# A change to a kernel

A Trainium2 kernel in raw Bass. Each change is traced through the code before it is run; then its result is given, and at the end why.

## The inputs

From the reference program:

~~~python
kernel_name = 'mk_adj_ffn_d2_adj_r2_b4b8c9'
~~~

The reference program's inputs, by name, type and shape:

~~~text
x: float32 [4096, 256]
adj: float32 [4096, 4096]
L0_gnn_W: float32 [256, 256]
L0_gnn_b: float32 [256]
L0_ffn_Wg: float32 [256, 8]
L0_ffn_bg: float32 [8]
L0_ffn_W1: float32 [8, 256, 1024]
L0_ffn_b1: float32 [8, 1024]
L0_ffn_W2: float32 [8, 1024, 256]
L0_ffn_b2: float32 [8, 256]
L1_gnn_W: float32 [256, 256]
L1_gnn_b: float32 [256]
~~~

## The kernel

This version passes the check below. Parts that the changes do not touch are left out, as marked.

~~~python
import concourse.bass as bass
from concourse import mybir
P = 128
T = 4096
NT = T // P
D = 256
DC = D // P
F = 1024
FC = F // P
E = 8
G = 8
NG = NT // G
SWEEP = 1024
NS = T // SWEEP
OT = SWEEP // P
JU = 4
NJG = NT // JU
SLOT = 256
# ... lines 19 to 21 left out
BLOCKS = 2 * MAX_PAIRS * SR
WS = 64.0
YS = 256.0
EPS = 1e-5
F32 = mybir.dt.float32
F16 = mybir.dt.float16
I32 = mybir.dt.int32
U8 = mybir.dt.uint8
# ... lines 30 to 32 left out
ds = bass.ds
UNITS = 2 * E * DC
W2_UNIT0 = E * DC
STAGES = 4
class Steps:
    def __init__(self, eng, sem, base=0):
        self.eng, self.sem, self.base, self.n = eng, sem, base, 0
    def did(self, ins):
        ins.then_inc(self.sem, 1)
        self.n += 1
    def wait(self):
        self.eng.wait_ge(self.sem, self.base + self.n)
    def link(self, ins):
        self.did(ins)
        self.wait()
def program(nc, x, adjT, W0, b0, Wg, bg, W1, b1t, W2, b2, WL, bL, identity, upper, out):
    adj8 = nc.dram_tensor("adj8", [NS, P, NT, SWEEP], U8, kind="Internal").ap()
    ln_rows = nc.dram_tensor("ln_rows", [T + P, 2 * D], F16, kind="Internal").ap()
    x_rows = nc.dram_tensor("x_rows", [T + P, D], F32, kind="Internal").ap()
    end = nc.sbuf_usable_end - 32
    bottom = -(-nc.sbuf_base // 64) * 64
    X_AT = (end - NT * D * 4) // 64 * 64
    W_AT = X_AT + NT * D * 4 - UNITS * 2 * 1024 * 2
    size = {F32: 4, F16: 2, I32: 4, U8: 1}
    class Region:
        def __init__(self, at, top):
            self.at, self.top = at, top
        def __call__(self, name, shape, dt):
            n = size[dt]
            for k in shape[1:]:
                n *= k
            t = nc.alloc_sbuf_tensor_at(name, shape, dt, offset=self.at)
            self.at += -(-n // 64) * 64
            assert self.at <= self.top, (name, self.at, self.top)
            return t
    keep = Region(bottom, W_AT)
    ident = keep("ident", [P, P], F32)
    ident16 = keep("ident16", [P, P], F16)
    before = keep("before", [P, P], F32)
    ones = keep("ones", [P, P], F32)
    zeros16 = keep("zeros16", [P, P], F16)
    b0_all = keep("b0_all", [P, D], F32)
    bL_all = keep("bL_all", [P, D], F32)
    bg_all = keep("bg_all", [P, E], F32)
    w0s = keep("w0s", [P, 2, DC, D], F16)
# ... lines 78 to 84 stand in the diff
    ve = keep("ve", [P, G], F32)
    std = keep("std", [P, G], F32)
    rstd = keep("rstd", [P, G], F32)
    nt1 = keep("nt1", [P, G], F32)
    nt2 = keep("nt2", [P, G], F32)
    degp = keep("degp", [P, NS, NT], F32)
    rdeg = keep("rdeg", [P, NT], F32)
    dinv = keep("dinv", [P, NT], F32)
    tokens = keep("tokens", [P, BLOCKS + 2 * SR], I32)
    gates = keep("gates", [P, BLOCKS], F32)
    table = keep("table", [P, 64], I32)
    xn = keep("xn", [P, 2, D], F32)
    WORK_AT = keep.at
# ... lines 98 to 106 stand in the diff
        if name not in sems:
            sems[name] = nc.alloc_semaphore(name)
        return sems[name]
    def norm_stats(v, st, tile, tag, turn):
        st.did(v.memset(carry[:, 0:1], 0.0))
        for b in range(G):
            st.did(v.bn_stats(stats[:, b, :], tile(b)))
        st.wait()
# ... lines 115 to 117 left out
        st.wait()
        v.tensor_scalar(ve[:, :], mv[:, :, 1], EPS, None, ALU.add).then_inc(sem(tag + "var_ready"), 1)
# ... lines 120 to 126 left out
    NORM_STEPS = 2 * G + 8
    V_NORM3 = NORM_STEPS + G + 28
    def norm_root(a, tag, turn):
        a.wait_ge(sem(tag + "var_ready"), turn + 1)
        a.activation(std[:, :], ve[:, :], ACT.Sqrt).then_inc(sem(tag + "std_ready"), 1)
    def transpose_tile(pe, src, dst):
        for c in range(DC):
            last = pe.transpose(dst[:, c * P:(c + 1) * P], src[:, c * P:(c + 1) * P], ident[:, :])
        return last
    def product(pe, dst, hi, lo, w):
        k = 0
        for c in range(DC):
            for left, right in ((hi, 0), (lo, 0), (hi, 1)):
# ... lines 140 to 157 stand in the diff
              (wg_sb[:, :, :], Wg.rearrange("(c p) n -> p c n", p=P)),
# ... lines 159 to 192 stand in the diff
            v.sem_inc(sem("adj_h_ready"), JU)
# ... lines 194 to 293 stand in the diff
            pe.sem_inc(sem("xT_ps_ready"), 2)
            pe.sem_inc(sem("hid_ps_ready"), 2)
# ... lines 296 to 337 stand in the diff
    second = w("second", [P, NT, E], F32)
    both = w("both", [P, NT, E], F32)
    rev = w("rev", [P, E], F32)
# ... lines 341 to 348 left out
    cnt = w("cnt", [P, NT], F32)
# ... lines 350 to 358 left out
    spare_i = w("spare_i", [P, 1], I32)
    spare = w("spare", [P, 1], F32)
# ... lines 361 to 367 stand in the diff
        return ap.unsqueeze(1).broadcast_to([P, NT, E])
    def over_experts(ap):
        return ap.unsqueeze(2).broadcast_to([P, NT, E])
# ... lines 371 to 380 stand in the diff
                            dst = dst.rearrange("p (f d) -> p f d", d=D)
                            src = src.rearrange("a p f d -> p (a f) d")
                        else:
                            src = src.rearrange("a p f -> p (a f)")
                        sp.dma_start(dst, src).then_inc(sem(f"unit_loaded{b}"), 16)
            for g in range(NG):
                mine_v = lambda rows: rows[g * G * P:(g + 1) * G * P, :].rearrange("(n p) d -> p n d", p=P)
                sp.wait_ge(sem("gn_ready"), 2 + (g + 1) * G)
# ... lines 389 to 419 stand in the diff
            st.link(v.tensor_tensor(col[3][:, :], dinv[:, :], dinv[:, :], ALU.mult))
            st.link(v.tensor_tensor(col[2][:, :], col[3][:, :], col[1][:, :], ALU.mult))
            st.link(v.tensor_scalar(col[3][:, :], col[2][:, :], -0.5, 1.5, ALU.mult, ALU.add))
# ... lines 423 to 425 left out
            per = NORM_STEPS
            with v.Fori(0, NG) as g:
                n = g * G
                st = Steps(v, sem("v_norm1"), g * per)
                v.wait_ge(sem("x1_ready"), n + G)
# ... lines 431 to 438 left out
                                        mv[:, k, 0:1], rstd[:, k:k + 1], ALU.subtract, ALU.mult).then_inc(sem("gn_ready"), 1)
# ... lines 440 to 504 left out
            with v.Fori(0, NT // 2) as h:
                for i in range(4):
# ... lines 507 to 510 left out
                    for k, factor in enumerate((number, wt[i % 2])):
                        last = v.tensor_scalar(blk_hot[i][:, k, :], count[:, 0:BLOCKS], blk[:, i % 2, ds(n, 1)],
                                               factor[:, ds(n, 1)], ALU.is_equal, ALU.mult)
                    last.then_inc(sem("blk_hot_ready"), 1)
# ... lines 515 to 523 left out
            st.did(v.tensor_copy(gates[:, :], pb[5][:, BLOCKS:2 * BLOCKS]))
            st.link(v.tensor_scalar(lack[:, :], pb[5][:, 0:BLOCKS], 0.0, spare[:, 0:1], ALU.is_equal, ALU.mult))
            st.link(v.tensor_tensor(lack[:, :], pb[5][:, 0:BLOCKS], lack[:, :], ALU.add))
# ... lines 527 to 539 stand in the diff
            a.sem_inc(sem("gT_ready"), 2)
            a.wait_ge(sem("cnt_ready"), 1)
            a.activation(col[2][:, :], col[1][:, :], ACT.Sqrt).then_inc(sem("cnt_root"), 1)
# ... lines 543 to 549 stand in the diff
                if g + 1 < NG:
                    means(g + 1)
                norm_root(a, "n1_", g)
                for k in range(G + 1):
                    if k < G:
                        a.wait_ge(sem("gn_ready"), n + k + 1 + 2)
                        a.copy(rows16[:, n + k, 0:D], xn[:, k % 2, :]).then_inc(sem("rows_hi_ready"), 1)
                    if k >= 1:
# ... lines 558 to 560 left out
                        a.copy(gT[:, q % 2, :], pb[q % 2][:, 0:D]).then_inc(sem("gT_ready"), 1)
# ... lines 562 to 575 stand in the diff
            pe.sem_inc(sem("gates_used"), 2)
            with pe.Fori(0, NG) as g:
                n = g * G
                for k in range(G + 1):
                    if k < G:
                        pe.wait_ge(sem("gn_ready"), n + k + 1 + 2)
                        pe.wait_ge(sem("gT_ready"), n + k + 1)
                        transpose_tile(pe, xn[:, k % 2, :], pb[k % 2]).then_inc(sem("gT_ps_ready"), 1)
                    if k >= 1:
                        q = k - 1
                        pe.wait_ge(sem("gT_ready"), n + q + 1 + 2)
                        for c in range(DC):
                            last = pe.matmul(pb[2][:, ds((n + q) * E, E)], gT[:, q % 2, c * P:(c + 1) * P], wg_sb[:, c, :],
# ... lines 589 to 599 left out
            with pe.Fori(0, NT // 2) as h:
                for i in range(4):
# ... lines 602 to 604 left out
                    pe.matmul(pb[5][:, 0:2 * BLOCKS], row_hot[i][:, :], blk_hot[i][:, :, :].rearrange("p k a -> p (k a)"),
                              start=False, stop=False, skip_group_check=True).then_inc(sem("inverse_used"), 1)
# ... lines 607 to 610 left out
    act_h = [w(f"act_h{i}", [P, 2, FC, SLOT], F16) for i in range(2)]
    y = [w(f"y{i}", [P, SR, D], F32) for i in range(2)]
    FQ = FC // 2
# ... lines 614 to 621 stand in the diff
            pool.sem_inc(sem("token_ready"), 1)
            pairs = pool.value_load(table[0:1, PAIRS_AT:PAIRS_AT + 1], min_val=1, max_val=MAX_PAIRS)
            def gather(s, i):
                pool.tensor_copy(token[i][:, :], tokens[:, ds(s * SR, SR)]).then_inc(sem("token_ready"), 1)
                pool.wait_ge(sem("token_ready"), s + 2)
                pool.sem_inc(sem("waited"), 1)
# ... lines 628 to 642 left out
                    pool.sem_inc(sem("waited"), 1)
# ... lines 644 to 647 left out
                        pool.sem_inc(sem("waited"), 1)
# ... lines 649 to 653 left out
        def _(pe):
# ... lines 655 to 657 left out
            def transposes(i):
                dst = pb[i][:, :].bitcast(F16).rearrange("p (h c n) -> p h c n", h=2, c=DC)
                for h in range(2):
                    for c in range(DC):
                        for r in range(SR):
                            last = pe.transpose(dst[:, h, c, r * P:(r + 1) * P],
                                                rows[i][:, r, h * D + c * P:h * D + (c + 1) * P], ident16[:, :])
                last.then_inc(sem("rT_ps_ready"), 1)
            pe.wait_ge(sem("rows_loaded0"), 16 * SR)
            transposes(0)
            with pe.Fori(0, pairs) as pr:
                for i in range(2):
# ... lines 670 to 672 left out
                    for q in range(FQ):
                        pe.wait_ge(sem("act_f_ready"), s * FQ + q + 1)
                        for k in range(2):
                            f = 2 * q + k
                            m = 0
# ... lines 678 to 684 stand in the diff
                    pe.wait_ge(sem(f"rows_loaded{1 - i}"), (pr + i) * (16 * SR) + 16 * SR)
# ... lines 686 to 688 left out
                    for q in range(FQ):
                        pe.wait_ge(sem("act_h_ready"), s * FQ + q + 1 + FQ)
                        for k in range(2):
                            f = 2 * q + k
                            for ah, wh in ((0, 0), (0, 1), (1, 0)):
                                for r in range(SR):
                                    last = pe.matmul(pb[6 + r][:, 0:D], act_h[i][:, ah, f, r * P:(r + 1) * P],
# ... lines 696 to 700 left out
        def _(a):
            a.sem_inc(sem("act_f_ready"), FQ)
            pairs = a.value_load(table[0:1, PAIRS_AT:PAIRS_AT + 1], min_val=1, max_val=MAX_PAIRS)
            with a.Fori(0, pairs) as pr:
                for i in range(2):
                    s = pr * 2 + i
                    e = a.value_load(table[0:1, ds(s, 1)], min_val=0, max_val=E - 1)
                    for q in range(FQ):
                        a.wait_ge(sem("act_ps_ready"), s * FQ + q + 1)
                        a.wait_ge(sem("act_h_ready"), s * FQ + q + 1)
                        for k in range(2):
                            last = a.activation(act_f[q][:, k, :], pb[2 + q][:, k * SLOT:(k + 1) * SLOT], ACT.Gelu,
                                                bias=b1_sb[:, ds(e * FC + (2 * q + k), 1)], scale=1.0 / WS)
                        last.then_inc(sem("act_f_ready"), 1)
        @block.vector
        def _(v):
            v.sem_inc(sem("rT_ready"), 1)
            v.sem_inc(sem("act_h_ready"), FQ)
            v.sem_inc(sem("y_taken"), 2)
            v.sem_inc(sem("y_scaled"), SR)
            pairs = v.value_load(table[0:1, PAIRS_AT:PAIRS_AT + 1], min_val=1, max_val=MAX_PAIRS)
# ... lines 722 to 727 stand in the diff
                for i in range(2):
                    s = pr * 2 + i
                    e = v.value_load(table[0:1, ds(s, 1)], min_val=0, max_val=E - 1)
                    v.wait_ge(sem("y_ps_ready"), s + 1)
                    for q in range(FQ):
                        v.wait_ge(sem("act_f_ready"), s * FQ + q + 1 + FQ)
                        hi = act_h[i][:, 0, 2 * q:2 * q + 2, :]
                        v.tensor_copy(hi, act_f[q][:, :, :]).then_inc(sem("act_hi_ready"), 1)
                        v.wait_ge(sem("act_hi_ready"), s * FQ + q + 1)
# ... lines 737 to 742 left out
                    for r in range(SR):
                        last = v.scalar_tensor_tensor(out=y_f[:, r, :], in0=pb[6 + r][:, 0:D], scalar=1.0 / WS,
# ... lines 745 to 755 left out
    AFTER_FEAT = w.at
    scale = nc.alloc_sbuf_tensor_at("scale", [P, G], F32, offset=AFTER_FEAT)
# ... lines 758 to 761 left out
        def _(sp):
            for g in range(NG):
                sp.dma_start(x_sb[:, g * G:(g + 1) * G, :], x_rows[g * G * P:(g + 1) * G * P, :].rearrange("(n p) d -> p n d", p=P)
                             ).then_inc(sem("x2_loaded"), 16)
                sp.wait_ge(sem("x2_loaded"), g * 16 + 16)
# ... lines 767 to 791 left out
        def _(a):
            a.sem_inc(sem("own_ready"), 2)
            with a.Fori(0, NG) as g:
                n = g * G
                norm_root(a, "n2_", g)
                for k in range(G):
                    a.wait_ge(sem("scaled_ready"), n + k + 1)
                    a.mul(feat[:, ds(n + k, 1), 0, :].rearrange("p a d -> p (a d)"), shift_f[:, k % 2, :], YS
                          ).then_inc(sem("feat_hi_ready"), 1)
                    a.activation(own[:, ds(n + k, 1), :].rearrange("p a d -> p (a d)"), shift_f[:, k % 2, :], ACT.Copy,
                                 scale=dinv[:, ds(n + k, 1)]).then_inc(sem("own_ready"), 1)
# ... lines 803 to 834 left out
    mine = lambda s: pb[4 * (s % 2):4 * (s % 2) + 4]
    other = lambda s: pb[4 * ((s + 1) % 2):4 * ((s + 1) % 2) + 4]
    with nc.Block() as block:
        @block.sync
        def _(sp):
            with sp.Fori(0, NS) as s:
                with sp.Fori(0, NJG // 2) as jp:
                    for i in range(2):
                        sp.wait_ge(sem("flags_ready"), ((s * (NJG // 2) + jp) * 2 + i) * JU + JU)
                        sp.dma_start(packed[i][:, :, :], adj8[ds(s, 1), :, ds((jp * 2 + i) * JU, JU), :].rearrange("a p j i -> p (a j) i")
                                     ).then_inc(sem(f"packed_loaded{i}"), 16)
            sp.wait_ge(sem("out_ready"), NG)
            sp.dma_start(out_v[:, (NG - 1) * G:, :], z[:, :, :]).then_inc(sem("last_stored"), 16)
            sp.wait_ge(sem("last_stored"), 16)
# ... lines 849 to 1004 left out
            def tile_sums(s, turn, jg, b):
                pe.wait_ge(sem("flags_ready"), turn * JU + b + 1 + 2 * JU)
                for i in range(OT):
                    for h in range(2):
                        last = pe.matmul(mine(s)[i // 2][:, (i % 2) * D:(i % 2 + 1) * D], flags[b][:, i * P:(i + 1) * P],
                                         feat[:, ds(jg * JU + b, 1), h, :].rearrange("p a d -> p (a d)"),
                                         start=False, stop=False, skip_group_check=True)
                last.then_inc(sem("flags_used"), 1)
# ... lines 1013 to 1076 left out
~~~

## The check

Each version is built for the chip and then run in the instruction-level simulator with its race detector on. The run must end, and the outputs must be finite and agree with the reference within bounds. A version can fail by a data race, a semaphore race, a deadlock, NaN or inf, wrong values, a read of memory that it has not written, or a refusal by the build. The simulator fills memory that was never written with NaN and refuses most reads of bytes that still belong to an earlier tile.

## Change 1, to the kernel above

~~~diff
--- before.py
+++ after.py
@@ -78,7 +78,6 @@
     wLs = keep("wLs", [P, 2, DC, D], F16)
     wg_sb = keep("wg_sb", [P, DC, E], F32)
     b1_sb = keep("b1_sb", [P, E * FC], F32)
-    b2_all = keep("b2_all", [P, E, D], F32)
     stats = keep("stats", [P, G, 6], F32)
     mv = keep("mv", [P, G, 2], F32)
     carry = keep("carry", [P, 2], F32)
@@ -98,9 +97,13 @@
     x_sb = Region(X_AT, end)("x_sb", [P, NT, D], F32)
     experts = Region(W_AT, end)("experts", [P, UNITS, 2, 1024], F16)
     work = Region(WORK_AT, W_AT)
-    agg = work("agg", [P, NT, D + 1], F32)
+    agg = work("agg", [P, NT, D], F32)
     rows16 = agg[:, :, :].bitcast(F16)
     AFTER_AGG = work.at
+    HALF_UNIT = 512
+    w1_flat = experts[:, 0:W2_UNIT0, :, :].rearrange("p u h (k f) -> p (u h k) f", f=HALF_UNIT)
+    def w1_part(half, h):
+        return w1_flat[:, ds(half * 2 + h, 1), :].rearrange("p a f -> p (a f)")
     pb = [nc.alloc_psum_tensor(f"bank{i}", [P, 512], F32) for i in range(8)]
     sems = {}
     def sem(name):
@@ -140,18 +143,25 @@
                 last = pe.matmul(dst[:, 0:D], left[:, c, :], w[:, right, c, :], start=(k == 0), stop=(k == 3 * DC - 1))
                 k += 1
         return last
-    w = Region(W_AT, X_AT)
-    hid_hi = w("hid_hi", [P, NT, D + 1], F16)
+    w = Region(W_AT + W2_UNIT0 * 4096, end)
+    hid_hi = w("hid_hi", [P, NT, D], F16)
     hid_lo = w("hid_lo", [P, NT, D], F16)
     adj_f = [w(f"adj_f{b}", [P, SWEEP], F32) for b in range(JU)]
     adj_h = [w(f"adj_h{b}", [P, SWEEP], F16) for b in range(JU)]
-    adj_b = [w(f"adj_b{b}", [P, SWEEP], U8) for b in range(JU)]
     w = Region(AFTER_AGG, W_AT)
+    adj_b = w("adj_b", [P, JU, SWEEP], U8)
+    seen = w("seen", [P, NS, SWEEP], F16)
     xT_hi = w("xT_hi", [P, 2, DC, P], F16)
     xT_lo = w("xT_lo", [P, 2, DC, P], F16)
     hid_f = w("hid_f", [P, 2, D], F32)
-    w_f = w("w_f", [P, 2, DC, D], F32)
     zrow = w("zrow", [P, 2 * D], F16)
+    ones16 = w("ones16", [P, 1], F16)
+    stats0 = w("stats0", [P, NT, 6], F32)
+    mv0 = w("mv0", [P, NT, 2], F32)
+    norm0 = [w(f"norm0{i}", [P, NT], F32) for i in range(5)]
+    half_f = w("half_f", [P, 2, DC, D], F32)
+    w_f = half_f
+    assert 2 * W2_UNIT0 == NS * NJG
     consts = [(ident[:, :], identity), (before[:, :], upper),
               (w_f[:, 0, :, :], W0.rearrange("(c p) n -> p c n", p=P)),
               (w_f[:, 1, :, :], WL.rearrange("(c p) n -> p c n", p=P)),
@@ -159,34 +169,55 @@
               (b0_all[:, :], b0.rearrange("(a n) -> a n", a=1).partition_broadcast(P)),
               (bL_all[:, :], bL.rearrange("(a n) -> a n", a=1).partition_broadcast(P)),
               (bg_all[:, :], bg.rearrange("(a n) -> a n", a=1).partition_broadcast(P)),
-              (b1_sb[:, :], b1t),
-              (b2_all[:, :, :].rearrange("p e n -> p (e n)"), b2.rearrange("(a e) n -> a (e n)", a=1).partition_broadcast(P))]
+              (b1_sb[:, :], b1t)]
     x_v = x.rearrange("(n p) d -> p n d", p=P)
     adj_v = adjT.rearrange("(j p) i -> j p i", p=P)
-    PROJ = G + 3
+    W1_half = W1.rearrange("e (c p) (h f) -> h (e c) p f", p=P, f=HALF_UNIT)
+    half_v = half_f[:, :, :, :].rearrange("p a c n -> p (a c n)")[:, 0:HALF_UNIT]
+    mine = lambda s: pb[4 * (s % 2):4 * (s % 2) + 4]
+    other = lambda s: pb[4 * ((s + 1) % 2):4 * ((s + 1) % 2) + 4]
+    COUNT_BANK = 0
+    assert NS % 2 == 0 and COUNT_BANK < 4
+    STEPS0 = JU + 3
     with nc.Block() as block:
         @block.sync
         def _(sp):
             for dst, src in consts:
                 sp.dma_start(dst, src).then_inc(sem("consts_loaded"), 16)
-            for g in range(NG):
-                sp.dma_start(x_sb[:, g * G:(g + 1) * G, :], x_v[:, g * G:(g + 1) * G, :]).then_inc(sem("x_loaded"), 16)
-                sp.wait_ge(sem("x_loaded"), g * 16 + 16)
-            with sp.Fori(0, NS) as s:
-                with sp.Fori(0, NJG) as jg:
-                    for b in range(JU):
-                        sp.wait_ge(sem("adj_h_ready"), s * NT + jg * JU + b + 1)
-                        sp.dma_start(adj_f[b][:, :], adj_v[ds(jg * JU + b, 1), :, ds(s * SWEEP, SWEEP)].rearrange("a p i -> p (a i)")
-                                     ).then_inc(sem(f"adj_f_full{b}"), 16)
+            with sp.Fori(0, 2) as h:
+                with sp.Fori(0, NS // 2) as k:
+                    with sp.Fori(0, NJG) as jg:
+                        for b in range(JU):
+                            sp.wait_ge(sem("adj_h_ready"), h * (NS // 2 * NT) + k * NT + jg * JU + b + 1)
+                            sp.dma_start(adj_f[b][:, :], adj_v[ds(jg * JU + b, 1), :, ds(h * (NS // 2 * SWEEP) + k * SWEEP, SWEEP)]
+                                         .rearrange("a p i -> p (a i)")).then_inc(sem(f"adj_f_full{b}"), 16)
+                        sp.wait_ge(sem("w1_lo"), h * (NS // 2 * NJG) + k * NJG + jg + 1)
+                        sp.dma_start(half_v, W1_half[ds(h, 1), ds(k * NJG + jg, 1)].rearrange("a b p f -> p (a b f)")
+                                     ).then_inc(sem("w1_loaded"), 16)
         @block.gpsimd
         def _(pool):
             pool.memset(zrow[:, :].bitcast(F32), 0.0).then_inc(sem("zrow_set"), 1)
             pool.memset(ones[:, :], 1.0).then_inc(sem("ones_set"), 1)
-            pool.memset(hid_hi[:, :, D:D + 1], 1.0).then_inc(sem("ones_set"), 1)
+            pool.memset(ones16[:, :], 1.0).then_inc(sem("ones_set"), 1)
             pool.memset(zeros16[:, :], 0.0).then_inc(sem("ones_set"), 1)
+            pool.memset(seen[:, :, :].bitcast(F32), 0.0).then_inc(sem("seen_ready"), 1)
             pool.wait_ge(sem("zrow_set"), 1)
             pool.dma_start(ln_rows[T:, :], zrow[:, 0:2 * D]).then_inc(sem("spare_zeroed"), 16)
             pool.dma_start(x_rows[T:, :], zrow[:, :].bitcast(F32)).then_inc(sem("spare_zeroed"), 16)
+            pool.sem_inc(sem("seen_ready"), JU - 1)
+            pool.wait_ge(sem("w_lo_ready"), 2)
+            pool.sem_inc(sem("w1_lo"), 1)
+            with pool.Fori(0, NS) as s:
+                with pool.Fori(0, NJG) as jg:
+                    for b in range(JU):
+                        q = s * NT + jg * JU + b
+                        total = seen[:, ds(s, 1), :].rearrange("p a i -> p (a i)")
+                        pool.wait_ge(sem("adj_h_ready"), q + 1 + JU)
+                        pool.wait_ge(sem("seen_ready"), q + JU)
+                        pool.tensor_tensor(total, total, adj_h[b][:, :], ALU.add).then_inc(sem("seen_ready"), 1)
+                    u = s * NJG + jg
+                    pool.wait_ge(sem("w1_hi"), u + 1)
+                    pool.tensor_tensor(w1_part(u, 1), half_v, w1_part(u, 0), ALU.subtract).then_inc(sem("w1_lo"), 1)
             pool.wait_ge(sem("spare_zeroed"), 32)
         @block.vector
         def _(v):
@@ -194,100 +225,138 @@
             v.sem_inc(sem("xT_lo_ready"), 2)
             v.sem_inc(sem("hid_f_ready"), 2)
             v.sem_inc(sem("hid_lo_ready"), 2)
-            st = Steps(v, sem("v_const"))
+            def flags_tile(s, turn, b):
+                q = turn * JU + b
+                v.wait_ge(sem(f"adj_f_full{b}"), turn * 16 + 16)
+                v.wait_ge(sem("adj_h_used"), q + 1)
+                v.wait_ge(sem("adj_b_ready"), q + 1)
+                v.wait_ge(sem("seen_ready"), q + 1)
+                v.tensor_scalar(adj_h[b][:, :], adj_f[b][:, :], 0.0, None, ALU.not_equal).then_inc(sem("adj_h_ready"), 1)
+            def hidden_step(n, k):
+                if k < JU:
+                    v.wait_ge(sem("xT_ps_ready"), n + k + 1)
+                    v.tensor_scalar(xn[:, k % 2, :], agg[:, ds(n + k, 1), :].rearrange("p a d -> p (a d)"),
+                                    mv0[:, ds(n + k, 1), 0:1].rearrange("p a d -> p (a d)"), norm0[1][:, ds(n + k, 1)],
+                                    ALU.subtract, ALU.mult).then_inc(sem("xn_ready"), 1)
+                if 0 <= k - 1 < JU:
+                    q = k - 1
+                    v.wait_ge(sem("xT_hi_ready"), n + q + 1)
+                    v.wait_ge(sem("hid_ps_ready"), n + q + 1)
+                    v.tensor_tensor(xT_lo[:, q % 2, :, :].rearrange("p c n -> p (c n)"), pb[4 + q % 2][:, 0:D],
+                                    xT_hi[:, q % 2, :, :].rearrange("p c n -> p (c n)"), ALU.subtract
+                                    ).then_inc(sem("xT_lo_ready"), 1)
+                if 0 <= k - 2 < JU:
+                    q = k - 2
+                    v.wait_ge(sem("hid_ps_ready"), n + q + 1 + 2)
+                    v.wait_ge(sem("hid_lo_ready"), n + q + 1)
+                    v.wait_ge(sem("hid_hi_ready"), n + q + 1)
+                    v.scalar_tensor_tensor(out=hid_f[:, q % 2, :], in0=pb[6 + q % 2][:, 0:D], scalar=1.0 / WS,
+                                           in1=b0_all[:, :], op0=ALU.mult, op1=ALU.add).then_inc(sem("hid_f_ready"), 1)
+                if 0 <= k - 3 < JU:
+                    q = k - 3
+                    v.wait_ge(sem("hid_hi_ready"), n + q + 1 + 2)
+                    v.tensor_tensor(hid_lo[:, ds(n + q, 1), :].rearrange("p a d -> p (a d)"), hid_f[:, q % 2, :],
+                                    hid_hi[:, ds(n + q, 1), :].rearrange("p a d -> p (a d)"), ALU.subtract
+                                    ).then_inc(sem("hid_lo_ready"), 1)
+            st = Steps(v, sem("v_norm0"))
+            var, r, t1, t2, root = norm0
+            for n in range(NT):
+                if n % G == 0:
+                    v.wait_ge(sem(f"x_loaded{n // G}"), 16)
+                    st.did(v.memset(carry[:, 0:1], 0.0))
+                st.did(v.bn_stats(stats0[:, n, :], agg[:, n, :]))
+                if n % G == G - 1:
+                    st.wait()
+            for n in range(NT):
+                st.did(v.bn_aggr(mv0[:, n, :], stats0[:, n, :]))
+            st.wait()
+            v.tensor_scalar(var[:, :], mv0[:, :, 1], EPS, None, ALU.add).then_inc(sem("n0_var_ready"), 1)
+            v.wait_ge(sem("n0_std_ready"), 1)
+            st.link(v.reciprocal(r[:, :], root[:, :]))
+            st.link(v.tensor_tensor(t1[:, :], r[:, :], r[:, :], ALU.mult))
+            st.link(v.tensor_tensor(t2[:, :], t1[:, :], var[:, :], ALU.mult))
+            st.link(v.tensor_scalar(t1[:, :], t2[:, :], -0.5, 1.5, ALU.mult, ALU.add))
+            st.link(v.tensor_tensor(t2[:, :], t1[:, :], r[:, :], ALU.mult))
+            st.link(v.tensor_copy(r[:, :], t2[:, :]))
             v.wait_ge(sem("consts_loaded"), 16 * len(consts))
             v.tensor_copy(ident16[:, :], ident[:, :]).then_inc(sem("ident16_ready"), 1)
-            v.wait_ge(sem("w_hi_ready"), 2)
             for k, ws in enumerate((w0s, wLs)):
-                last = v.scalar_tensor_tensor(out=ws[:, 1, :, :], in0=w_f[:, k, :, :], scalar=WS, in1=ws[:, 0, :, :],
-                                              op0=ALU.mult, op1=ALU.subtract)
-                last.then_inc(sem("w_lo_ready"), 1)
-            per = NORM_STEPS
-            with v.Fori(0, NG) as g:
-                st = Steps(v, sem("v_norm0"), g * per)
-                v.wait_ge(sem("x_loaded"), g * 16 + 16)
-                norm_stats(v, st, lambda b: x_sb[:, ds(g * G + b, 1), :].rearrange("p a d -> p (a d)"), "n0_", g)
-                assert st.n == per
-                for k in range(PROJ):
-                    n, b = g * G, k % 2
-                    if k < G:
-                        v.wait_ge(sem("xT_ps_ready"), n + k + 1)
-                        v.tensor_scalar(xn[:, b, :], x_sb[:, ds(n + k, 1), :].rearrange("p a d -> p (a d)"),
-                                        mv[:, k, 0:1], rstd[:, k:k + 1], ALU.subtract, ALU.mult).then_inc(sem("xn_ready"), 1)
-                    if 0 <= k - 1 < G:
-                        q = k - 1
-                        v.wait_ge(sem("xT_hi_ready"), n + q + 1)
-                        v.wait_ge(sem("hid_ps_ready"), n + q + 1)
-                        v.tensor_tensor(xT_lo[:, q % 2, :, :].rearrange("p c n -> p (c n)"), pb[q % 2][:, 0:D],
-                                        xT_hi[:, q % 2, :, :].rearrange("p c n -> p (c n)"), ALU.subtract
-                                        ).then_inc(sem("xT_lo_ready"), 1)
-                    if 0 <= k - 2 < G:
-                        q = k - 2
-                        v.wait_ge(sem("hid_ps_ready"), n + q + 1 + 2)
-                        v.wait_ge(sem("hid_lo_ready"), n + q + 1)
-                        v.wait_ge(sem("hid_hi_ready"), n + q + 1)
-                        v.scalar_tensor_tensor(out=hid_f[:, q % 2, :], in0=pb[2 + q % 2][:, 0:D], scalar=1.0 / WS,
-                                               in1=b0_all[:, :], op0=ALU.mult, op1=ALU.add).then_inc(sem("hid_f_ready"), 1)
-                    if 0 <= k - 3 < G:
-                        q = k - 3
-                        v.wait_ge(sem("hid_hi_ready"), n + q + 1 + 2)
-                        v.tensor_tensor(hid_lo[:, ds(n + q, 1), :].rearrange("p a d -> p (a d)"), hid_f[:, q % 2, :],
-                                        hid_hi[:, ds(n + q, 1), 0:D].rearrange("p a d -> p (a d)"), ALU.subtract
-                                        ).then_inc(sem("hid_lo_ready"), 1)
-            with v.Fori(0, NS) as s:
+                v.wait_ge(sem("w_hi_ready"), k + 1)
+                v.scalar_tensor_tensor(out=ws[:, 1, :, :], in0=w_f[:, k, :, :], scalar=WS, in1=ws[:, 0, :, :],
+                                       op0=ALU.mult, op1=ALU.subtract).then_inc(sem("w_lo_ready"), 1)
+            for k in range(STEPS0):
+                hidden_step(0, k)
+            with v.Fori(0, NJG - 1) as jg:
+                for k in range(STEPS0):
+                    if k < JU:
+                        flags_tile(0, jg, k)
+                    hidden_step((jg + 1) * JU, k)
+            for b in range(JU):
+                flags_tile(0, NJG - 1, b)
+            for s in range(1, NS):
                 with v.Fori(0, NJG) as jg:
                     for b in range(JU):
-                        q = s * NT + jg * JU + b
-                        v.wait_ge(sem(f"adj_f_full{b}"), (s * NJG + jg) * 16 + 16)
-                        v.wait_ge(sem("adj_h_used"), q + 1)
-                        v.wait_ge(sem("adj_b_ready"), q + 1)
-                        v.tensor_scalar(adj_h[b][:, :], adj_f[b][:, :], 0.0, None, ALU.not_equal
-                                        ).then_inc(sem("adj_h_ready"), 1)
+                        flags_tile(s, jg + s * NJG, b)
         @block.scalar
         def _(a):
             a.sem_inc(sem("adj_b_ready"), JU)
-            for b in range(JU):
-                a.sem_inc(sem(f"adj_b_stored{b}"), 16)
+            a.sem_inc(sem("adj_b_stored"), 16)
             a.sem_inc(sem("hid_hi_ready"), 2)
+            for g in range(NG):
+                a.dma_start(agg[:, g * G:(g + 1) * G, :], x_v[:, g * G:(g + 1) * G, :]).then_inc(sem(f"x_loaded{g}"), 16)
             a.wait_ge(sem("consts_loaded"), 16 * len(consts))
             for k, ws in enumerate((w0s, wLs)):
                 a.mul(ws[:, 0, :, :], w_f[:, k, :, :], WS).then_inc(sem("w_hi_ready"), 1)
-            with a.Fori(0, NG) as g:
-                norm_root(a, "n0_", g)
-                for k in range(PROJ):
-                    n = g * G
-                    if 0 <= k - 1 < G:
-                        q = k - 1
-                        a.wait_ge(sem("xT_ps_ready"), n + q + 1 + 2)
-                        a.wait_ge(sem("hid_ps_ready"), n + q + 1)
-                        a.copy(xT_hi[:, q % 2, :, :].rearrange("p c n -> p (c n)"), pb[q % 2][:, 0:D]
-                               ).then_inc(sem("xT_hi_ready"), 1)
-                    if 0 <= k - 2 < G:
-                        q = k - 2
-                        a.wait_ge(sem("hid_f_ready"), n + q + 1 + 2)
-                        a.copy(hid_hi[:, ds(n + q, 1), 0:D].rearrange("p a d -> p (a d)"), hid_f[:, q % 2, :]
-                               ).then_inc(sem("hid_hi_ready"), 1)
-            with a.Fori(0, NS) as s:
-                with a.Fori(0, NJG) as jg:
-                    for b in range(JU):
-                        q = s * NT + jg * JU + b
-                        a.wait_ge(sem("adj_h_ready"), q + 1 + JU)
-                        a.wait_ge(sem(f"adj_b_stored{b}"), (s * NJG + jg) * 16 + 16)
-                        a.activation(adj_b[b][:, :], adj_h[b][:, :], ACT.Copy,
-                                     accum_out=degp[:, ds(s, 1), ds(jg * JU + b, 1)].rearrange("p a j -> p (a j)")
-                                     ).then_inc(sem("adj_b_ready"), 1)
-                        a.wait_ge(sem("adj_b_ready"), q + 1 + JU)
-                        a.dma_start(adj8[ds(s, 1), :, ds(jg * JU + b, 1), :].rearrange("a p j i -> p (a j i)"),
-                                    adj_b[b][:, :]).then_inc(sem(f"adj_b_stored{b}"), 16)
-                for i in range(OT):
-                    if i < OT - 1:
-                        a.wait_ge(sem("sums_ready"), (s * NJG + NJG - 1) * (OT - 1) + i + 1)
-                    else:
-                        a.wait_ge(sem("adj_h_used"), s * NT + NT + JU)
-                    a.copy(agg[:, ds(s * OT + i, 1), :].rearrange("p a d -> p (a d)"), pb[i][:, 0:D + 1]
-                           ).then_inc(sem("sums_taken"), 1)
+            a.wait_ge(sem("n0_var_ready"), 1)
+            a.activation(norm0[4][:, :], norm0[0][:, :], ACT.Sqrt).then_inc(sem("n0_std_ready"), 1)
+            def pack(s, turn, jg, b):
+                q = turn * JU + b
+                a.wait_ge(sem("adj_h_ready"), q + 1 + JU)
+                if b == 0:
+                    a.wait_ge(sem("adj_b_stored"), turn * 16 + 16)
+                a.activation(adj_b[:, b, :], adj_h[b][:, :], ACT.Copy,
+                             accum_out=degp[:, s, ds(jg * JU + b, 1)]).then_inc(sem("adj_b_ready"), 1)
+            def end_turn(s, turn, jg):
+                a.wait_ge(sem("adj_b_ready"), turn * JU + JU + JU)
+                a.dma_start(adj8[s, :, ds(jg * JU, JU), :], adj_b[:, :, :]).then_inc(sem("adj_b_stored"), 16)
+                a.wait_ge(sem("w1_loaded"), turn * 16 + 16)
+                a.mul(half_v, half_v, WS).then_inc(sem("w1_scaled"), 1)
+                a.wait_ge(sem("w1_scaled"), turn + 1)
+                a.copy(w1_part(turn, 0), half_v).then_inc(sem("w1_hi"), 1)
+            def hidden_step(n, k):
+                if 0 <= k - 1 < JU:
+                    q = k - 1
+                    a.wait_ge(sem("xT_ps_ready"), n + q + 1 + 2)
+                    a.wait_ge(sem("hid_ps_ready"), n + q + 1)
+                    a.copy(xT_hi[:, q % 2, :, :].rearrange("p c n -> p (c n)"), pb[4 + q % 2][:, 0:D]
+                           ).then_inc(sem("xT_hi_ready"), 1)
+                if 0 <= k - 2 < JU:
+                    q = k - 2
+                    a.wait_ge(sem("hid_f_ready"), n + q + 1 + 2)
+                    a.copy(hid_hi[:, ds(n + q, 1), :].rearrange("p a d -> p (a d)"), hid_f[:, q % 2, :]
+                           ).then_inc(sem("hid_hi_ready"), 1)
+            for k in range(STEPS0):
+                hidden_step(0, k)
+            with a.Fori(0, NJG - 1) as jg:
+                for k in range(STEPS0):
+                    if k < JU:
+                        pack(0, jg, jg, k)
+                    hidden_step((jg + 1) * JU, k)
+                end_turn(0, jg, jg)
             for b in range(JU):
-                a.wait_ge(sem(f"adj_b_stored{b}"), 16 * NS * NJG + 16)
+                pack(0, NJG - 1, NJG - 1, b)
+            end_turn(0, NJG - 1, NJG - 1)
+            for s in range(NS):
+                if s:
+                    with a.Fori(0, NJG) as jg:
+                        for b in range(JU):
+                            pack(s, jg + s * NJG, jg, b)
+                        end_turn(s, jg + s * NJG, jg)
+                a.wait_ge(sem("adj_h_used"), (s + 1) * NT + JU)
+                for i in range(OT // 2):
+                    n = s * OT + 2 * i
+                    a.copy(agg[:, n:n + 2, :].rearrange("p a d -> p (a d)"), mine(s)[i][:, :]).then_inc(sem("sums_taken"), 1)
+            a.wait_ge(sem("adj_b_stored"), 16 * NS * NJG + 16)
         @block.tensor
         def _(pe):
             pe.sem_inc(sem("adj_h_used"), JU)
@@ -296,42 +365,59 @@
             pe.wait_ge(sem("consts_loaded"), 16 * len(consts))
             pe.wait_ge(sem("ones_set"), 3)
             pe.wait_ge(sem("w_lo_ready"), 2)
-            with pe.Fori(0, NG) as g:
-                for k in range(G + 1):
-                    n = g * G
-                    if k < G:
-                        pe.wait_ge(sem("xn_ready"), n + k + 1)
-                        pe.wait_ge(sem("xT_lo_ready"), n + k + 1)
-                        transpose_tile(pe, xn[:, k % 2, :], pb[k % 2]).then_inc(sem("xT_ps_ready"), 1)
-                    if k >= 1:
-                        q = k - 1
-                        pe.wait_ge(sem("xT_lo_ready"), n + q + 1 + 2)
-                        pe.wait_ge(sem("hid_f_ready"), n + q + 1)
-                        product(pe, pb[2 + q % 2], xT_hi[:, q % 2, :, :], xT_lo[:, q % 2, :, :], w0s
-                                ).then_inc(sem("hid_ps_ready"), 1)
+            def hidden_transpose(n, k):
+                pe.wait_ge(sem("xn_ready"), n + k + 1)
+                pe.wait_ge(sem("xT_lo_ready"), n + k + 1)
+                transpose_tile(pe, xn[:, k % 2, :], pb[4 + k % 2]).then_inc(sem("xT_ps_ready"), 1)
+            def hidden_product(n, q):
+                pe.wait_ge(sem("xT_lo_ready"), n + q + 1 + 2)
+                pe.wait_ge(sem("hid_f_ready"), n + q + 1)
+                product(pe, pb[6 + q % 2], xT_hi[:, q % 2, :, :], xT_lo[:, q % 2, :, :], w0s
+                        ).then_inc(sem("hid_ps_ready"), 1)
+            def tile_sums(s, turn, jg, b):
+                pe.wait_ge(sem("adj_h_ready"), turn * JU + b + 1 + JU)
+                for i in range(OT):
+                    for part in (hid_hi, hid_lo):
+                        last = pe.matmul(mine(s)[i // 2][:, (i % 2) * D:(i % 2 + 1) * D], adj_h[b][:, i * P:(i + 1) * P],
+                                         part[:, ds(jg * JU + b, 1), :].rearrange("p a d -> p (a d)"),
+                                         start=False, stop=False, skip_group_check=True)
+                last.then_inc(sem("adj_h_used"), 1)
+            def open_sums(s):
+                for bank in mine(s):
+                    pe.matmul(bank[:, :], zeros16[:, :], w0s[:, :, 0, :], start=True, stop=False, skip_group_check=True)
+            for k in range(JU + 1):
+                if k < JU:
+                    hidden_transpose(0, k)
+                if k:
+                    hidden_product(0, k - 1)
+            open_sums(0)
+            with pe.Fori(0, NJG - 1) as jg:
+                n = (jg + 1) * JU
+                pe.wait_ge(sem("hid_lo_ready"), jg * JU + JU + 2)
+                for b in range(JU):
+                    tile_sums(0, jg, jg, b)
+                    hidden_transpose(n, b)
+                    if b:
+                        hidden_product(n, b - 1)
+                hidden_product(n, JU - 1)
             pe.wait_ge(sem("hid_lo_ready"), NT + 2)
-            pe.sem_inc(sem("sums_taken"), OT)
-            with pe.Fori(0, NS) as s:
-                for i in range(OT):
-                    pe.wait_ge(sem("sums_taken"), s * OT + i + 1)
-                    pe.matmul(pb[i][:, 0:D + 1], zeros16[:, :], hid_hi[:, 0, :], start=True, stop=False, skip_group_check=True)
+            for b in range(JU):
+                tile_sums(0, NJG - 1, NJG - 1, b)
+            for s in range(1, NS):
+                if s >= 2:
+                    pe.wait_ge(sem("sums_taken"), (s - 1) * (OT // 2))
+                open_sums(s)
                 with pe.Fori(0, NJG) as jg:
                     for b in range(JU):
-                        q = s * NT + jg * JU + b
-                        pe.wait_ge(sem("adj_h_ready"), q + 1 + JU)
-                        for i in range(OT):
-                            block_T = adj_h[b][:, i * P:(i + 1) * P]
-                            pe.matmul(pb[i][:, 0:D + 1], block_T, hid_hi[:, ds(jg * JU + b, 1), :].rearrange("p a d -> p (a d)"),
-                                      start=False, stop=False, skip_group_check=True)
-                            last = pe.matmul(pb[i][:, 0:D], block_T, hid_lo[:, ds(jg * JU + b, 1), :].rearrange("p a d -> p (a d)"),
-                                             start=False, stop=(b == JU - 1), skip_group_check=True)
-                            if b == JU - 1 and i < OT - 1:
-                                last.then_inc(sem("sums_ready"), 1)
-                        last.then_inc(sem("adj_h_used"), 1)
+                        tile_sums(s, jg + s * NJG, jg, b)
+            pe.wait_ge(sem("sums_taken"), (NS - 1) * (OT // 2))
+            pe.wait_ge(sem("seen_ready"), NS * NT + JU)
+            for n in range(NT):
+                pe.matmul(pb[COUNT_BANK][:, n:n + 1], seen[:, n // OT, (n % OT) * P:(n % OT + 1) * P], ones16[:, :],
+                          start=True, stop=True)
     w = Region(AFTER_AGG, W_AT)
     stage = [w(f"stage{b}", [P, 1024], F32) for b in range(STAGES)]
     gT = w("gT", [P, 2, D], F32)
-    w = Region(W_AT + W2_UNIT0 * 4096, X_AT)
     score = w("score", [P, NT, E], F32)
     key = w("key", [P, NT, E], F32)
     first = w("first", [P, NT, E], F32)
@@ -361,7 +447,6 @@
     row_hot = [w(f"row_hot{i}", [P, P], F32) for i in range(4)]
     blk_hot = [w(f"blk_hot{i}", [P, 2, BLOCKS], F32) for i in range(4)]
     lack = w("lack", [P, BLOCKS], F32)
-    W1_u = W1.rearrange("e (c p) f -> (e c) p f", p=P)
     W2_u = W2.rearrange("e (h f p) d -> (e h) p f d", p=P, f=FC // 2)
     PAIRS_AT = 2 * MAX_PAIRS
     def over_tiles(ap):
@@ -371,10 +456,12 @@
     with nc.Block() as block:
         @block.sync
         def _(sp):
-            def load_units(part, view, n):
+            for g in range(NG):
+                sp.dma_start(x_sb[:, g * G:(g + 1) * G, :], x_v[:, g * G:(g + 1) * G, :]).then_inc(sem(f"x_again{g}"), 16)
+            def load_units(view, n):
                 with sp.Fori(0, n // STAGES) as turn:
                     for b in range(STAGES):
-                        sp.wait_ge(sem("unit_lo"), part + turn * STAGES + b + 1)
+                        sp.wait_ge(sem("unit_lo"), turn * STAGES + b + 1)
                         dst = stage[b][:, :]
                         src = view[ds(turn * STAGES + b, 1)]
                         if len(src.shape) == 4:
@@ -389,31 +476,36 @@
                 sp.dma_start(mine_v(x_rows), x_sb[:, g * G:(g + 1) * G, :]).then_inc(sem("x1_stored"), 16)
                 sp.wait_ge(sem("rows_lo_ready"), 2 + (g + 1) * G)
                 sp.dma_start(mine_v(ln_rows), rows16[:, g * G:(g + 1) * G, 0:2 * D]).then_inc(sem("ln_stored"), 16)
-            load_units(0, W1_u, W2_UNIT0)
-            load_units(W2_UNIT0, W2_u, UNITS - W2_UNIT0)
+            load_units(W2_u, UNITS - W2_UNIT0)
             sp.wait_ge(sem("x1_stored"), 16 * NG)
             sp.wait_ge(sem("ln_stored"), 16 * NG)
         @block.gpsimd
         def _(pool):
+            pool.sem_inc(sem("unit_lo"), STAGES)
             pool.iota(slots_i[:, :], [[1, 2 * MAX_PAIRS]], base=0, channel_multiplier=0).then_inc(sem("slots_ready"), 1)
             pool.iota(number_i[:, :], [[P, NT]], base=1, channel_multiplier=1).then_inc(sem("slots_ready"), 1)
             pool.iota(count_i[:, :], [[1, P]], base=0, channel_multiplier=0).then_inc(sem("slots_ready"), 1)
             pool.iota(spare_i[:, :], [[1, 1]], base=T + 1, channel_multiplier=1).then_inc(sem("slots_ready"), 1)
-            with pool.Fori(0, NG) as g:
-                for b in range(G):
-                    tile = x_sb[:, ds(g * G + b, 1), :].rearrange("p a d -> p (a d)")
-                    pool.wait_ge(sem("mean_ready"), g * G + b + 1)
-                    pool.tensor_tensor(tile, tile, agg[:, ds(g * G + b, 1), 0:D].rearrange("p a d -> p (a d)"), ALU.add
-                                       ).then_inc(sem("x1_ready"), 1)
+            for g in range(NG):
+                pool.wait_ge(sem(f"x_again{g}"), 16)
+                for n in range(g * G, (g + 1) * G):
+                    pool.wait_ge(sem("mean_ready"), n + 1)
+                    pool.tensor_tensor(x_sb[:, n, :], x_sb[:, n, :], agg[:, n, :], ALU.add).then_inc(sem("x1_ready"), 1)
+            with pool.Fori(0, (UNITS - W2_UNIT0) // STAGES) as turn:
+                for b in range(STAGES):
+                    u = turn * STAGES + b
+                    pool.wait_ge(sem("unit_hi"), u + 1)
+                    pool.tensor_tensor(experts[:, ds(u + W2_UNIT0, 1), 1, :].rearrange("p a f -> p (a f)"), stage[b][:, :],
+                                       experts[:, ds(u + W2_UNIT0, 1), 0, :].rearrange("p a f -> p (a f)"), ALU.subtract
+                                       ).then_inc(sem("unit_lo"), 1)
         @block.vector
         def _(v):
             v.sem_inc(sem("gn_ready"), 2)
             v.sem_inc(sem("rows_lo_ready"), 2)
-            v.sem_inc(sem("unit_lo"), STAGES)
             st = Steps(v, sem("v_deg"))
             st.link(v.tensor_reduce(col[0][:, :], degp[:, :, :].rearrange("p s j -> p j s"), AX, ALU.add))
             v.reciprocal(rdeg[:, :], col[0][:, :]).then_inc(sem("rdeg_ready"), 1)
-            st.link(v.tensor_scalar(cnt[:, :], agg[:, :, D], 1.0, None, ALU.add))
+            st.link(v.tensor_scalar(cnt[:, :], pb[COUNT_BANK][:, 0:NT], 1.0, None, ALU.add))
             v.tensor_scalar(col[1][:, :], cnt[:, :], 1e-30, None, ALU.max).then_inc(sem("cnt_ready"), 1)
             v.wait_ge(sem("cnt_root"), 1)
             st.link(v.reciprocal(dinv[:, :], col[2][:, :]))
@@ -527,13 +619,6 @@
             st.did(v.tensor_scalar(tokens[:, 0:BLOCKS], lack[:, :], -1.0, None, ALU.add))
             st.link(v.tensor_scalar(tokens[:, BLOCKS:BLOCKS + 2 * SR], spare[:, 0:1].broadcast_to([P, 2 * SR]), -1.0, None, ALU.add))
             v.sem_inc(sem("routing_done"), 1)
-            with v.Fori(0, UNITS // STAGES) as turn:
-                for b in range(STAGES):
-                    u = turn * STAGES
-                    v.wait_ge(sem("unit_hi"), u + b + 1)
-                    v.scalar_tensor_tensor(out=experts[:, ds(u + b, 1), 1, :].rearrange("p a f -> p (a f)"), in0=stage[b][:, :],
-                                           scalar=WS, in1=experts[:, ds(u + b, 1), 0, :].rearrange("p a f -> p (a f)"),
-                                           op0=ALU.mult, op1=ALU.subtract).then_inc(sem("unit_lo"), 1)
         @block.scalar
         def _(a):
             a.sem_inc(sem("rows_hi_ready"), 2)
@@ -543,7 +628,7 @@
             a.wait_ge(sem("rdeg_ready"), 1)
             def means(g):
                 for n in range(g * G, (g + 1) * G):
-                    a.activation(agg[:, n, 0:D], agg[:, n, 0:D], ACT.Copy, scale=rdeg[:, n:n + 1]).then_inc(sem("mean_ready"), 1)
+                    a.activation(agg[:, n, :], agg[:, n, :], ACT.Copy, scale=rdeg[:, n:n + 1]).then_inc(sem("mean_ready"), 1)
             means(0)
             for g in range(NG):
                 n = g * G
@@ -562,14 +647,16 @@
             a.wait_ge(sem("logits_ready"), 1)
             a.activation(score[:, :, :].rearrange("p n e -> p (n e)"), key[:, :, :].rearrange("p n e -> p (n e)"),
                          ACT.Exp).then_inc(sem("exp_ready"), 1)
-            a.wait_ge(sem("routing_done"), 1)
             a.wait_ge(sem("x1_stored"), 16 * NG)
-            for part, n in ((0, W2_UNIT0), (W2_UNIT0, UNITS - W2_UNIT0)):
-                with a.Fori(0, n // STAGES) as turn:
-                    for b in range(STAGES):
-                        a.wait_ge(sem(f"unit_loaded{b}"), (part // STAGES) * 16 + turn * 16 + 16)
-                        a.mul(experts[:, ds(turn * STAGES + part + b, 1), 0, :].rearrange("p a f -> p (a f)"), stage[b][:, :], WS
-                              ).then_inc(sem("unit_hi"), 1)
+            a.wait_ge(sem("gn_ready"), NT + 2)
+            with a.Fori(0, (UNITS - W2_UNIT0) // STAGES) as turn:
+                for b in range(STAGES):
+                    u = turn * STAGES + b
+                    a.wait_ge(sem(f"unit_loaded{b}"), turn * 16 + 16)
+                    a.mul(stage[b][:, :], stage[b][:, :], WS).then_inc(sem("unit_scaled"), 1)
+                    a.wait_ge(sem("unit_scaled"), u + 1)
+                    a.copy(experts[:, ds(u + W2_UNIT0, 1), 0, :].rearrange("p a f -> p (a f)"), stage[b][:, :]
+                           ).then_inc(sem("unit_hi"), 1)
         @block.tensor
         def _(pe):
             pe.sem_inc(sem("gT_ps_ready"), 2)
@@ -614,8 +701,13 @@
     token = [w(f"token{i}", [P, SR], I32) for i in range(2)]
     token_y = w("token_y", [P, SR], I32)
     y_f = w("y_f", [P, SR, D], F32)
+    b2_all = w("b2_all", [P, E, D], F32)
     UH = 1024 // D
     with nc.Block() as block:
+        @block.sync
+        def _(sp):
+            sp.dma_start(b2_all[:, :, :].rearrange("p e n -> p (e n)"), b2.rearrange("(a e) n -> a (e n)", a=1).partition_broadcast(P)
+                         ).then_inc(sem("b2_loaded"), 16)
         @block.gpsimd
         def _(pool):
             pool.sem_inc(sem("y_free"), 2)
@@ -678,7 +770,7 @@
                             for c in range(DC):
                                 for wh, xh in ((0, 0), (0, 1), (1, 0)):
                                     last = pe.matmul(pb[2 + q][:, k * SLOT:(k + 1) * SLOT],
-                                                     experts[:, ds(e * DC + c, 1), wh, f * P:(f + 1) * P].rearrange("p a m -> p (a m)"),
+                                                     w1_part(e * DC + (f // FQ * W2_UNIT0 + c), wh)[:, (f % FQ) * P:(f % FQ + 1) * P],
                                                      rT[i][:, xh, c, :], start=(m == 0), stop=(m == 5))
                                     m += 1
                         last.then_inc(sem("act_ps_ready"), 1)
@@ -722,6 +814,7 @@
             def take_rows(i):
                 v.tensor_copy(rT[i][:, :, :, :].rearrange("p h c n -> p (h c n)"), pb[i][:, :].bitcast(F16)
                               ).then_inc(sem("rT_ready"), 1)
+            v.wait_ge(sem("b2_loaded"), 16)
             v.wait_ge(sem("rT_ps_ready"), 1 + 1)
             take_rows(0)
             with v.Fori(0, pairs) as pr:
~~~

### Trace

1. Hunks in order.
- `b2_all` leaves `keep`.
- `agg` shrinks to D columns; `w1_flat` and `w1_part` view `experts[:, 0:16]`.
- `hid_*`, `adj_f`, `adj_h` move to `W_AT+65536`; new `adj_b`, `seen`, `ones16`, `stats0`, `mv0`, `norm0`, `half_f` (alias `w_f`).
- Block 1 sync and pool: adjacency loop, W1 halves (`w1_lo`, `w1_loaded`, `w1_hi`), `seen_ready`.
- Block 1 vector and scalar: x in `agg` (`x_loaded{g}`), hidden steps on banks 4-7, one `adj_b_stored`, `sums_taken`.
- Block 1 tensor: sums in `mine(s)`, counts into bank 0.
- Routing buffers follow `gT`; `W1_u` removed.
- Block 2: `x_again{g}`, W2 units only, low part on pool, `cnt` from `pb[0]`, `routing_done` wait removed, `unit_scaled`.
- Block 3: `b2_all` load (`b2_loaded`), W1 read through `w1_part`.

2. Space. `W_AT = X_AT - 98304`. The upper region has 65536 bytes; it takes 16384 + 16384 + 16384 + 8192 = 57344. `adj_f` starts at `X_AT`, and block 1 no longer touches `x_sb`. After `agg`: 4096 + 8192 + 2048 + 2048 + 1024 + 64 + 768 + 256 + 640 + 4096 = 23232, against 9216 before, with 8320 freed. The block 2 and block 3 totals depend on lines left out.

3. Does the W1 load clobber `w_f`? `half_v` is the first 512 floats, W0. The DMA waits `w1_lo >= turn+1`; the first count follows `pool.wait_ge(sem("w_lo_ready"), 2)`, after both readers. Turn 0: load gives 16, `a.mul`, wait `w1_scaled 1`, copy, `w1_hi 1`, pool subtract, `w1_lo 2`, which releases turn 1. Turn 31 waits 32 and 512. One DMA is in flight at a time, so the chain is closed.

4. W1 index. Turn u = h·16 + k·8 + jg loads half h, unit ec = k·8 + jg, into rows 2u and 2u+1. The reader uses `e * DC + (f // FQ * W2_UNIT0 + c)` with FQ = 4. For e=3, c=1, f=6: u = 23 (h=1, ec=7), columns 256:384, global column 768 = 6·128. All 64 rows are written under `experts`.

5. `adj_h` ring. Sync waits `adj_h_ready >= q+1` (preset 4); its column h·2048 + k·1024 equals s·1024. The vector write q waits `adj_h_used`, `adj_b_ready` and `seen_ready` at q+1. Pool add q waits `seen_ready >= q+4` and leaves q+5, so q+1 means add q−4 has finished. The last value is 132 = `NS * NT + JU`, which matches the PE wait. `adj_b`: b=0 waits `turn*16+16`; the store waits `turn*4+8`; the final wait is 528.

6. The start of `seen_ready`. Two increments form the preset: `pool.memset(seen...).then_inc(sem("seen_ready"), 1)` and later `pool.sem_inc(sem("seen_ready"), JU - 1)`. Between them stands only `pool.wait_ge(sem("zrow_set"), 1)`, which covers the first memset and not the `seen` memset, the fifth. The Trainium skill, "PSUM — Partial Sum Buffer", states that a sequencer instruction waits only for earlier instructions to be dispatched, so its increment can fire while they still run. The value can therefore go 0→1→4 or 0→3→4. The pool's own first wait is 4 and needs both. The vector wait at q=0 is `seen_ready >= 1`, and either increment alone meets it. Does the vector engine already stand behind both? Its earlier waits reach the pool only through PE's `ones_set 3`, which covers the memsets before `seen`; it never waits on `w1_lo`. Every other printed preset is a `sem_inc` placed ahead of the engine increments of its semaphore. This wait guards no data at q=0, yet it is a wait that two unordered increments can meet.

7. Deadlock in the s=0 interleave? Take one trip, tiles numbered from n. PE order: sums 0, T0, sums 1, T1, P0, sums 2, T2, P1, sums 3, T3, P2, P3. Vector k=1 issues flags 1 and xn 1 before `xT_lo` 0, which needs T0 and scalar's `xT_hi` 0 (after pack 1). At k=2, `xT_lo` 1 needs T1, and `hid_f` 0 needs P0, which needs `xT_lo` 0. At k=4, `hid_f` 2 needs P2 and `hid_lo` 0 from k=3. `end_turn` needs W1 load `turn`, which needs the pool subtract of turn−1, which needs only turn−1 work. Each wait points backwards.

8. PSUM. `open_sums(1)` writes banks 4-7 after `pe.wait_ge(sem("hid_lo_ready"), NT + 2)`. That chains through `hid_hi` to the reads of banks 6-7, and `xT_lo_ready` covers banks 4-5. `open_sums(2)` waits `sums_taken 4`, s=3 waits 8, and the counts wait 12, the copies of s=2 out of banks 0-3. The opening rhs `w0s[:, :, 0, :]` has 512 finite columns, one bank. Scalar reads `mine(s)` after `adj_h_used >= (s+1)*32+4`, carried by the last matmul; the Trainium skill, "TensorE: Matmul & The Clock Gate", states that matmuls end in program order. The two halves of a bank accumulate without a second start. Each count matmul with `start=True` clears bits and leaves data, so columns 0..31 survive. No pool operand lies in PSUM.

9. x in `agg`. Each `x_loaded{g}` has one DMA. The sums overwrite `agg[0:8]` only after PE has consumed all 32 `xn` tiles. The norm chain is linked step by step, and `var` is ordered through `n0_std_ready`. `seen` holds at most 32, exact in F16, and the column sum over partitions equals the old ones-column count.

10. Block 2. `cnt` reads bank 0 under `st.link`, ahead of `gn_ready`, which the transposes into `pb[0]` wait for. The count matmuls carry no increment and rest on the block boundary, whose handling is not printed. W2 units overlap `x_sb`; scalar waits `x1_stored 64` and `gn_ready 34`, and the pool waits `unit_hi`. The routing buffers have left the W2 bytes, so the removed `routing_done` wait guards nothing there. The `unit_lo` preset of 4 is the pool's first instruction; stage b reloads after the subtract of u−4.

11. Block 3. The vector engine, the expected reader of `b2_all` (its line is left out), waits `b2_loaded 16` before its loop.

12. Weighing. Data ordering, indices, banks and progress all close on printed lines. The one open point is step 6: `v.wait_ge(sem("seen_ready"), 1)` at the first `flags_tile`, against a memset increment and a `sem_inc` that nothing orders. It lies in block 1 and is present on every schedule. If the detector counts the two pool increments as ordered, the version should pass, with the unformed block 2 space total as the remaining risk. The forecast is a semaphore race.

Verdict before the run: it fails with a semaphore race (chance of passing: 40 in 100).

### Result

The version failed with a semaphore race.

~~~text
SemaphoreRace: DVE (I-471) waits for semaphore $110 seen_ready >= 1, which can be met by Pool (I-227) (incremented it to 1) and also by Pool (I-231) (incremented it to 4): on hardware the wait may pass after either.
~~~

## Trying a fix

Step 6 found this fault: Pool I-227 is the `seen` memset's increment to 1, Pool I-231 the `sem_inc` to 4, and DVE I-471 the `seen_ready >= 1` wait. The preset has to precede the memset, as every other printed preset precedes its engine increments.

~~~diff
--- before.py
+++ after.py
@@ -201,9 +201,9 @@
             pool.memset(ones16[:, :], 1.0).then_inc(sem("ones_set"), 1)
             pool.memset(zeros16[:, :], 0.0).then_inc(sem("ones_set"), 1)
+            pool.sem_inc(sem("seen_ready"), JU - 1)
             pool.memset(seen[:, :, :].bitcast(F32), 0.0).then_inc(sem("seen_ready"), 1)
             pool.wait_ge(sem("zrow_set"), 1)
             pool.dma_start(ln_rows[T:, :], zrow[:, 0:2 * D]).then_inc(sem("spare_zeroed"), 16)
             pool.dma_start(x_rows[T:, :], zrow[:, :].bitcast(F32)).then_inc(sem("spare_zeroed"), 16)
-            pool.sem_inc(sem("seen_ready"), JU - 1)
             pool.wait_ge(sem("w_lo_ready"), 2)
             pool.sem_inc(sem("w1_lo"), 1)
~~~

The count now goes 0, 3, 4: the preset meets the vector waits for 1 to 3, and the memset's increment is ordered after it. The pool's first wait for 4 still needs the memset, so no add reads unset bytes. Totals stay 132 and no space moves. The remaining risk is a later fault that the race hid, in blocks 2 and 3 or in left-out lines; a pass is likely. Chance of passing: 77 in 100.

The patched version passed the check.

The run confirms that the patched version passes, though it was not run on a chip. The patch cures the fault by order and gives up no part of the change. "The preset has to precede the memset" is too strong: a Pool wait for the memset's completion between the two increments would order them as well.

## Why change 1 failed

The deciding rule: an increment that a wait did not count, but that can meet the wait in place of one that it counted, is safe only when it is ordered after that wait or after the increments that the wait counted; neither held here. Before the change the reuse of an `adj_h` slot waited on `adj_h_used` and `adj_b_ready` alone, each preset by one `sem_inc` ahead of its engine increments. Only the checker objects: vector waits 1 to 4 guard first writes of `adj_h`, which have no earlier reader, and Pool's first wait needs both increments.

The trace in hindsight. Step 6 decided it, and its argument holds. Its sentence that only `pool.wait_ge(sem("zrow_set"), 1)` stands between the two increments is inexact: the two `pool.dma_start` lines stand there as well, and the run shows that they do not order the increments either. The doubt in step 12, whether the detector treats the two Pool increments as ordered, is settled: it does not. The space totals left open in step 2 fit, since the build succeeded. Steps 10 and 11 rested on matter not printed (the block boundary, the `b2_all` reader); the patched version leaves those lines unchanged and passes. Step 12 is therefore too strong where it says that data ordering closes on printed lines and that step 6 is the one open point. The trace named no second fault, and the run of the patched version showed none.

To carry over. When two increments that nothing orders make up a semaphore's preset, as an instruction's `then_inc` and a later `sem_inc` on the same engine do here, list every wait whose value lies below the full preset and check whether either increment alone meets it. Such a wait, when each of the two increments alone meets it and its engine stands behind neither, races unless the other increment is ordered after the wait or after the increment that met it. To order the two, place the `sem_inc` ahead of the instruction, or put a wait on the instruction's completion between them.
